# A change to a kernel

A Trainium2 kernel in raw Bass. Each change is traced through the code before it is run; then its result is given, and at the end why.

## The inputs

From the reference program:

~~~python
kernel_name = 'mk_cond_seq_d4_seqx_r4_98c09a'
~~~

The reference program's inputs, by name, type and shape:

~~~text
x: float32 [2, 1024, 256]
cond_1024: float32 [2, 256]
L0_cond_attention_weights: float32 [256, 16]
L0_cond_temperature: float32 [1, 1, 16]
L0_cond_values: float32 [256, 16, 64]
L0_cond_operator: float32 [1024, 256]
L0_cond_ff1: float32 [512, 256]
L0_cond_ff1_bias: float32 [1, 1, 256]
L0_cond_ff2: float32 [256, 256]
L0_cond_ff2_bias: float32 [1, 1, 256]
L0_cond_ln_gamma: float32 [256]
L0_cond_ln_beta: float32 [256]
L1_cond_norm1_w: float32 [256]
L1_cond_film1_w: float32 [256, 512]
L1_cond_film1_b: float32 [512]
L1_cond_q_w: float32 [256, 256]
L1_cond_q_b: float32 [256]
L1_cond_k_w: float32 [256, 256]
L1_cond_k_b: float32 [256]
L1_cond_v_w: float32 [256, 256]
L1_cond_v_b: float32 [256]
L1_cond_proj_w: float32 [256, 256]
L1_cond_proj_b: float32 [256]
L1_cond_norm2_w: float32 [256]
L1_cond_film2_w: float32 [256, 512]
L1_cond_film2_b: float32 [512]
L1_cond_mlp_w1: float32 [256, 1024]
L1_cond_mlp_b1: float32 [1024]
L1_cond_mlp_w2: float32 [1024, 256]
L1_cond_mlp_b2: float32 [256]
L2_cond_ln_g: float32 [256]
L2_cond_ln_b: float32 [256]
L2_cond_Wg: float32 [256, 256]
L2_cond_bg: float32 [256]
L2_cond_Wb: float32 [256, 256]
L2_cond_bb: float32 [256]
L2_cond_Wqkv: float32 [768, 256]
L2_cond_bqkv: float32 [768]
L2_cond_Wp: float32 [256, 256]
L2_cond_bp: float32 [256]
L2_cond_W1: float32 [1024, 256]
L2_cond_b1: float32 [1024]
L2_cond_W2: float32 [256, 1024]
L2_cond_b2: float32 [256]
L3_cond_W_ada: float32 [256, 256]
L3_cond_b_ada: float32 [256]
L3_cond_ln1_g: float32 [256]
L3_cond_ln1_b: float32 [256]
L3_cond_Wqkv: float32 [3072, 256]
L3_cond_qn_g: float32 [64]
L3_cond_qn_b: float32 [64]
L3_cond_kn_g: float32 [64]
L3_cond_kn_b: float32 [64]
L3_cond_Wout: float32 [256, 1024]
L3_cond_mlp_g: float32 [256]
L3_cond_mlp_b: float32 [256]
L3_cond_Wgate: float32 [8, 256]
L3_cond_fc1s: float32 [8, 1024, 256]
L3_cond_b1s: float32 [8, 1024]
L3_cond_fc2s: float32 [8, 256, 1024]
L3_cond_b2s: float32 [8, 256]
~~~

## The kernel

This version passes the check below. Parts that the changes do not touch are left out, as marked.

~~~python
from contextlib import ExitStack
import concourse.bass as bass
from concourse import mybir
F32 = mybir.dt.float32
BF16 = mybir.dt.bfloat16
F32R = mybir.dt.float32r
U32 = mybir.dt.uint32
I32 = mybir.dt.int32
ALU = mybir.AluOpType
ACT = mybir.ActivationFunctionType
AX = mybir.AxisListType
P = 128
B, S, D = 2, 1024, 256
T = B * S // P
TB = S // P
KF = D // P
C = 512
NC = B * S // C
TC = C // P
H = 16
# ... lines 21 to 27 left out
    def sem(self, name):
        self.held.append(self.nc.alloc_semaphore(name=name))
        return self.held[-1]
# ... lines 31 to 44 left out
    def sb(self, name, shape, dt=F32):
        return self.ctx.enter_context(self.nc.sbuf_tensor(f"{self.name}_{name}", shape, dt))
    def ps(self, name, shape=(P, C), dt=F32):
        return self.ctx.enter_context(self.nc.psum_tensor(f"{self.name}_{name}", list(shape), dt))
    def sem(self, name):
        return self.sems.sem(f"{self.name}_{name}")
# ... lines 51 to 93 left out
class LaterGains:
    HD = 64
# ... lines 96 to 190 left out
class CentredWeights:
    HD = 64
    NQ = 3 * H * 64
# ... lines 194 to 197 left out
        self.sums = 0
# ... lines 199 to 212 left out
    def pool_centre(self, pool, k, between):
        turned, after = between
# ... lines 215 to 229 left out
        for i in range(3):
# ... lines 231 to 233 left out
            hi, lo = (self.g[n][:, k * self.NQ + i * 2 * C:k * self.NQ + (i + 1) * 2 * C] for n in ("w3hi", "w3lo"))
# ... lines 235 to 237 left out
def layer0(nc, sems, g, x, w, w1, w2, w3, nt):
    EPS_ATT, EPS_LN = 1e-30, 1e-6
    FT = H * 64 // P
    with Stage(nc, sems, "l0") as s:
        X, xT = g["X"], g["xT"]
        aw = s.sb("aw", [P, KF, H])
        val = [s.sb(f"val_{n}", [P, KF, H * 64], F32R) for n in ("hi", "lo")]
        op = [s.sb(f"op_{n}", [P, FT, D], F32R) for n in ("hi", "lo")]
# ... lines 246 to 253 left out
        cp = [s.sb(f"csum_{n}", [P, KF, C], F32R) for n in ("hi", "lo")]
# ... lines 255 to 262 left out
        ap = [s.sb(f"aT_{n}", [P, 3, C], F32R) for n in ("hi", "lo")]
# ... lines 264 to 271 left out
        bank = [s.ps(f"bank{i}") for i in range(8)]
        film = Film(s, g, w1, bank[6:8])
        later = LaterGains(s, g, w2, w3, film, bank[6:8])
# ... lines 275 to 380 left out
        def _(act):
# ... lines 382 to 395 left out
            for b in range(B):
                act.wait_ge(attmax, b + 1)
                for c in range(S // C):
                    act.activation(att[:, b * S + c * C:b * S + (c + 1) * C], scores[b * 2 + c][0:H, :], ACT.Exp,
                                   bias=nbias[:, b:b + 1], scale=temp[:, 0:1]).then_inc(attexp, 1)
                if b == 0:
# ... lines 402 to 405 left out
                    for m in range(KF):
                        act.activation(hbias[:, m, :], bank[3][:, m * B:(m + 1) * B], ACT.Identity,
                                       bias=b1[:, m:m + 1]).then_inc(vecd, 1)
# ... lines 409 to 569 left out
        def _(dve):
# ... lines 571 to 603 left out
            PIECES = 4
# ... lines 605 to 695 left out
class NormTurn:
# ... lines 697 to 759 left out
    def act_scale(self, act, c):
        b = c * C // S
        for kf in range(KF):
            act.wait_ge(self.turned, c * KF + kf + 1)
            act.activation(self.out[:, c % self.bufs, kf, :], self.banks[kf][:, :], ACT.Identity,
                           bias=self.shift[:, kf, b:b + 1], scale=self.gain[:, kf, b:b + 1]).then_inc(self.ready, 1)
# ... lines 766 to 807 left out
def layer1_qkv(nc, sems, g, w, norm):
    with Stage(nc, sems, "l1qkv") as s:
        full, vf = s.sb("qk", [P, 2 * KF, C]), s.sb("v", [P, TC, D])
# ... lines 811 to 819 left out
        bank = [s.ps(f"bank{i}") for i in range(8)]
        nt = norm.attach(s, g["gain"][:, 0], g["shift"][:, 0], g["ident"], bank[0:2])
        chain0, inverse0, root0, gained0, done0 = (s.sem(f"l0_{n}") for n in ("chain", "inverse", "root", "gained", "done"))
        loaded, scaled, qks, qkc, vs, vc, qkh, qkl, vh, vl = (s.sem(n) for n in (
# ... lines 824 to 834 left out
        def _(act):
# ... lines 836 to 846 left out
            def qk(c):
                for n, (bias, sc) in enumerate(((bqs, SC), (bk, 1.0))):
                    for m in range(KF):
# ... lines 850 to 852 left out
                        act.activation(full[:, n * KF + m, :], bank[2 + n * KF + m][:, :], ACT.Identity,
                                       bias=bias[:, m:m + 1], scale=sc).then_inc(qkc, 1)
# ... lines 855 to 903 left out
        def _(dve):
# ... lines 905 to 925 left out
            def values(c):
                for i in range(2 * KF):
                    dve.wait_ge(qkc, c * 4 + i + 1)
                    dve.tensor_copy(qk_part(0, c, i), full[:, i, :]).then_inc(qkh, 1)
                if c == 0:
                    dve.wait_ge(bvd, 1)
                for t in range(TC):
                    dve.wait_ge(vs, c * 2 + t // 2 + 1)
                    if c >= 1:
                        dve.wait_ge(vl, (c - 1) * TC + t + 1)
                    dve.tensor_tensor(vf[:, t, :], bank[6 + t // 2][:, (t % 2) * D:(t % 2 + 1) * D],
                                      bv[:, :], ALU.add).then_inc(vc, 1)
                for t in range(TC):
                    dve.wait_ge(vc, c * TC + t + 1)
# ... lines 940 to 948 left out
        def _(pool):
            for c in range(NC):
                for i in range(2 * KF):
                    pool.wait_ge(qkh, c * 4 + i + 1)
                    pool.tensor_tensor(qk_part(1, c, i), full[:, i, :], qk_part(0, c, i).bitcast(F32),
                                       ALU.subtract).then_inc(qkl, 1)
                for t in range(TC):
                    tt = c * TC + t
                    pool.wait_ge(vh, tt + 1)
                    pool.tensor_tensor(g["vp"][1][:, tt, :], vf[:, t, :], g["vp"][0][:, tt, :].bitcast(F32),
                                       ALU.subtract).then_inc(vl, 1)
def layer1_attention(nc, sems, g, w, nt):
    with Stage(nc, sems, "l1att") as s:
# ... lines 962 to 964 left out
        pT = [s.sb(f"pT_{n}", [P, 4, TB, P], F32R) for n in ("hi", "lo")]
# ... lines 966 to 969 left out
        (loaded, xbs, scores, maxes, exps, filled, his, emptied, outs, added, inverse) = (s.sem(n) for n in (
# ... lines 971 to 1024 left out
        def _(dve):
            def empty(t):
                for half in range(2):
                    dve.wait_ge(his, 2 * t + half + 1)
                    dve.tensor_tensor(place(1, t, half), ring[half][:, :].rearrange("p (k q) -> p k q", k=TC),
                                      place(0, t, half).bitcast(F32), ALU.subtract).then_inc(emptied, 1)
# ... lines 1031 to 1052 left out
        def _(act):
            def high(t):
                if t >= 4:
                    act.wait_ge(outs, t - 3)
                for half in range(2):
                    act.wait_ge(filled, 2 * t + half + 1)
                    act.activation(place(0, t, half), ring[half][:, :].rearrange("p (k q) -> p k q", k=TC),
                                   ACT.Copy).then_inc(his, 1)
            for t in range(T + 1):
                if t >= 1:
                    high(t - 1)
                if t < T:
# ... lines 1065 to 1067 left out
                    act.activation(prob[:, t % 2, :], score[t % 2][:, :], ACT.Exp, bias=nmax[:, t:t + 1],
# ... lines 1069 to 1071 left out
def layer1_mlp(nc, sems, g, w, w2nd, norm, nxt):
    F = 4 * D // P
    with Stage(nc, sems, "l1mlp") as s:
# ... lines 1075 to 1079 left out
        yp = [s.sb(f"y_{n}", [P, 2, F, C], F32R) for n in ("hi", "lo")]
        w1p = [s.sb(f"w1_{n}", [P, KF, 4 * D], F32R) for n in ("hi", "lo")]
        w2p = [s.sb(f"w2_{n}", [P, F, D], F32R) for n in ("hi", "lo")]
        xp = [s.sb(f"x_{n}", [P, 2, KF, C], F32R) for n in ("hi", "lo")]
        bank = [s.ps(f"bank{i}") for i in range(8)]
# ... lines 1085 to 1108 left out
        def _(pool):
            pool.wait_ge(loaded, 32)
            for c in range(NC):
                if c >= 2:
                    pool.wait_ge(downs, (c - 1) * 2)
                for j in range(F):
                    n = c * F + j
                    pool.wait_ge(yhs, n + 1)
                    pool.tensor_tensor(yp[1][:, c % 2, j, :], y[:, n % 4, :], yp[0][:, c % 2, j, :].bitcast(F32),
                                       ALU.subtract).then_inc(yls, 1)
# ... lines 1119 to 1121 left out
        def _(act):
            def high(quads):
                for q in quads:
                    src, hi, lo = quarters[q]
                    if q >= 2:
                        act.wait_ge(wloaded[q // 4], 16)
                    act.activation(hi, src, ACT.Copy).then_inc(whs, 1)
# ... lines 1129 to 1133 left out
            for c in range(NC):
# ... lines 1135 to 1137 left out
                for j in range(F):
# ... lines 1139 to 1144 left out
                    act.activation(y[:, n % 4, :], bank[2 + n % 4][:, :], ACT.Gelu, bias=b1[:, j:j + 1]).then_inc(upc, 1)
# ... lines 1146 to 1183 left out
        def _(dve):
            def split(c):
# ... lines 1186 to 1190 left out
                for kf in range(KF):
                    dve.wait_ge(xhs, c * KF + kf + 1)
                    dve.tensor_tensor(xp[1][:, c % 2, kf, :], nt.out[:, c % 2, kf, :], xp[0][:, c % 2, kf, :].bitcast(F32),
                                      ALU.subtract).then_inc(xls, 1)
# ... lines 1195 to 1200 left out
            def low(quads, made):
                for q in quads:
                    src, hi, lo = quarters[q]
                    dve.wait_ge(whs, q + 1)
                    dve.tensor_tensor(lo, src, hi.bitcast(F32), ALU.subtract).then_inc(made, 1)
# ... lines 1206 to 1231 left out
def load_head_part(sp, tiles, parts, n, part, hd, loaded):
    (K, Q), (q, k) = tiles, parts
    p_, c = divmod(part, 2)
# ... lines 1235 to 1237 left out
class Heads:
    LAG = 4
    N = B * H
    LOADS = 8
    def __init__(self, s, parts, V, out, ident, hd, vscale, tiles, pending):
# ... lines 1243 to 1245 left out
        self.vs = s.sb("vs", [P, 2, TB, hd])
# ... lines 1247 to 1255 left out
        self.stored = [s.sem(f"stored{i}") for i in range(2)]
# ... lines 1257 to 1265 left out
    def sp_program(self, sp):
# ... lines 1267 to 1271 left out
        def load_v(n):
            b, at = n // H, n % H * self.hd
            self.need(sp, self.outs, n - 1)
            sp.dma_start(self.vs[:, n % 2, :, :],
                         self.V[b, :, :, at:at + self.hd].rearrange("k p c -> p k c")).then_inc(self.vloaded[n % 2], 16)
        def store(n):
            sp.wait_ge(self.ocopied, n + 1)
            for c in range(2):
                sp.dma_start(self.out[n, :, c * C:(c + 1) * C],
                             self.osb[c * self.hd:(c + 1) * self.hd, n % 2, :]).then_inc(self.stored[n % 2], 16)
        load_v(0)
        for sem, value in self.pending:
            sp.wait_ge(sem, value)
        for n in range(self.N + 2):
# ... lines 1286 to 1289 left out
            if n >= 2:
                store(n - 2)
            if 0 <= n - self.PREFETCH < NC // B * self.side.LOADS:
                if n == self.PREFETCH:
                    for u in range(2):
                        sp.wait_ge(self.stored[u], 16 * H)
                self.side.sp_load(sp, *divmod(n - self.PREFETCH, self.side.LOADS))
        for u in range(2):
            sp.wait_ge(self.stored[u], 16 * self.N)
    def pe_program(self, pe):
        def score(g):
            n, t = divmod(g, TB)
            u = n % 2
            if t == 0:
                self.need(pe, self.loaded[u], (n // 2 + u) * 16 * self.LOADS)
# ... lines 1305 to 1324 left out
        def mix(n, kk):
# ... lines 1326 to 1330 left out
            for c in range(2):
                mm = pe.matmul(self.ob[c * self.hd:(c + 1) * self.hd, :], self.vs[:, n % 2, kk, :],
# ... lines 1333 to 1335 left out
        for g in range(0, TB * self.N + self.LAG + TB, 2):
# ... lines 1337 to 1341 left out
            n, kk = divmod(g - self.LAG - TB, TB)
# ... lines 1343 to 1347 left out
    def empty(self, eng, g, half):
        if not 0 <= g < TB * self.N:
            return
        n, t = divmod(g, TB)
# ... lines 1352 to 1381 left out
    def act_program(self, act):
        def ocopy(n):
            act.wait_ge(self.outs, n + 1)
            self.need(act, self.stored[n % 2], 32 * (n // 2))
            act.activation(self.osb[:, n % 2, :], self.ob[:, :], ACT.Copy).then_inc(self.ocopied, 1)
        def exponents(g):
# ... lines 1388 to 1391 left out
            act.activation(self.prob[:, q, :], self.score[g % 2][:, :], ACT.Exp, bias=self.nmax[:, q:q + 1],
                           accum_out=self.total[:, q:q + 1]).then_inc(self.exps, 1)
        for g in range(0, TB * self.N + self.LAG + TB + 2, 2):
            self.empty(act, g - self.LAG, 0)
            n, k = divmod(g - self.LAG - 2 * TB, TB)
# ... lines 1397 to 1410 left out
def load_pair(sp, tiles, parts, m, hd, loaded):
    (K, Q), (q, k) = tiles, parts
    for h in range(2):
        n, r = 2 * m + h, 64 * h
        sp.dma_start(Q[r:r + 2 * hd, :].bitcast(F32), q[n, :, :, :].rearrange("p d s -> (p d) s")).then_inc(loaded, 16)
        sp.dma_start(K[r + hd:r + 3 * hd, :].bitcast(F32), k[n, :, :, :].rearrange("p d s -> (p d) s")).then_inc(loaded, 16)
        sp.dma_start(Q[r + 2 * hd:r + 3 * hd, :].bitcast(F32), q[n, 0, :, :]).then_inc(loaded, 16)
        sp.dma_start(K[r:r + hd, :].bitcast(F32), k[n, 0, :, :]).then_inc(loaded, 16)
class NarrowPairs:
# ... lines 1420 to 1422 left out
    EARLY = 2
    LOADS = 8
# ... lines 1425 to 1427 left out
    def __init__(self, s, parts, V, out, ident, hd, vscale, tiles, pending, later):
        self.V, (self.out, self.sums), self.hd, self.vscale = V, out, hd, vscale
# ... lines 1430 to 1432 left out
        self.vs = s.sb("vs", [P, self.SLOTS, 2, TB, self.mw])
# ... lines 1434 to 1439 left out
        self.score = [s.ps(f"score{i}") for i in range(3)]
        self.ob = s.ps("out")
        self.loaded = [s.sem(f"loaded{i}") for i in range(self.SLOTS)]
        self.stored = [s.sem(f"stored{i}") for i in range(2)]
        (self.constants, self.staged, self.rowsums, self.maxes, self.high, self.split, self.turned, self.shifted,
         self.scores, self.exps, self.mixed, self.ocopied) = (s.sem(n) for n in (
# ... lines 1446 to 1452 stand in the diff
    def there(self, m):
        return 0 <= m < self.N
    def ahead(self, m, k):
        return (m + 1, k + 4) if k < 4 else (m + 2, k - 4)
    def part(self, mr, phase, i):
        return (1 - phase, i, 2 * phase + i) if mr < self.N else (1 - i, phase, 2 * phase + i)
    TURNS = range(-2, B * H // 2 + 1)
    def sp_program(self, sp):
        hd = self.hd
        def load(m):
            u = m % self.SLOTS
            self.need(sp, self.scores, 4 * TB * (m - self.SLOTS + 1))
            load_pair(sp, (self.K[u], self.Q[u]), (self.q, self.k), m, hd, self.loaded[u])
        def store(m):
            o = m % 2
            sp.wait_ge(self.ocopied, m + 1)
            for h in range(2):
                for c in range(2):
                    r = self.mw * (2 * h + c)
                    sp.dma_start(self.out[2 * m + h, :, c * C:(c + 1) * C], self.osb[r:r + hd, o, :]).then_inc(self.stored[o], 16)
            sp.dma_start(self.sums[2 * m:2 * m + 2, :].rearrange("a (c w) -> (a c) w", w=C),
                         self.osb[hd:P:self.mw, o, :]).then_inc(self.stored[o], 16)
# ... lines 1475 to 1482 left out
        self.second_load(sp)
        self.last_store(sp)
        for sem, value in self.pending:
            sp.wait_ge(sem, value)
        self.side.sp_load(sp, 0)
        for m in self.TURNS:
# ... lines 1489 to 1493 left out
            if self.there(m - 1):
                store(m - 1)
# ... lines 1496 to 1501 left out
            if m == self.N - 4:
                sp.wait_ge(self.staged, self.N)
                for u in range(2):
                    sp.wait_ge(self.stored[u], 16 * self.STORES * self.N // 4)
# ... lines 1506 to 1509 left out
        for u in range(2):
            sp.wait_ge(self.stored[u], 16 * self.STORES * self.N // 2)
    def pe_program(self, pe):
        def row(m, t, h, c):
            u, r = m % self.SLOTS, 64 * h
# ... lines 1515 to 1522 stand in the diff
            if c == 1:
                mm.then_inc(self.rowsums, 1)
        def ahead_of_scores(t, h, c):
            r = 64 * h
            pe.matmul(self.score[2 - 2 * h][:, :], self.Q[0][r:r + self.SPLIT, t * P:(t + 1) * P],
# ... lines 1528 to 1536 left out
        def mix(m, k, part):
# ... lines 1538 to 1544 left out
            for h in range(2):
                for c in range(2):
                    r = self.mw * (2 * h + c)
                    mm = pe.matmul(self.ob[r:r + self.mw, at:at + w], self.vs[:, m % self.SLOTS, h, k, :],
# ... lines 1549 to 1572 left out
    def dve_program(self, dve):
        for m in self.TURNS:
            for k in range(TB):
# ... lines 1576 to 1585 left out
                if tr == TB - 1:
# ... lines 1587 to 1592 left out
                    dve.tensor_tensor(parts[:, :, 1, :], nm, parts[:, :, 0, :].bitcast(F32), ALU.subtract).then_inc(self.split, 1)
# ... lines 1594 to 1609 left out
    def act_program(self, act):
        def ocopy(m):
            act.wait_ge(self.mixed, TB * (m + 1))
            self.need(act, self.stored[m % 2], 16 * self.STORES * (m // 2))
            act.activation(self.osb[:, m % 2, :], self.ob[:, :], ACT.Copy).then_inc(self.ocopied, 1)
        for sem, value in self.pending:
# ... lines 1616 to 1633 left out
    def pool_program(self, pool):
        for u in range(self.SLOTS):
            pool.memset(self.vs[:, u, :, :, :], 1.0 / self.vscale).then_inc(self.constants, 1)
        for m in range(self.N):
# ... lines 1638 to 1644 left out
            for h in range(2):
                ins = pool.tensor_copy(self.vs[:, m % self.SLOTS, h, :, 0:self.hd], self.V[:, 2 * m + h, :, :])
            ins.then_inc(self.staged, 1)
        for c in range(NC // B):
            self.tokens.pool_shift(pool, c)
def layer2_qkv(nc, sems, g, w, norm):
    HD = D // H
    with Stage(nc, sems, "l2qkv") as s:
# ... lines 1653 to 1659 stand in the diff
        NW, NX = KF * 3 * D, 2 * KF * C
        free = g["w3hi"][:, :], g["w3lo"][:, :]
        wparts = [f[:, 0:NW] for f in free]
        wparts = [x.rearrange("p (k c m) -> p k c m", k=KF, c=3) for x in wparts]
# ... lines 1664 to 1671 stand in the diff
            for n in range(4):
                qk, m = divmod(n, KF)
                for part, (src, made) in enumerate(((hi, his), (lo, los))):
                    sp.wait_ge(made, c * 4 + n + 1)
                    h0 = b * H + m * (P // HD)
                    sp.dma_start(g["q2k2"][qk][h0:h0 + P // HD, part, :, at:at + C],
# ... lines 1678 to 1696 stand in the diff
            for k in range(KF):
                pool.wait_ge(whs, k + 1)
                pool.tensor_tensor(wparts[1][:, k], wv_[:, k], wparts[0][:, k].bitcast(F32), ALU.subtract).then_inc(wls, 1)
            for u in range(NarrowPairs.SLOTS):
                nt.split_low(pool, u)
                pool.wait_ge(nt.split, (u + 1) * KF)
                for h in range(2):
                    pool.memset(g["l2K"][u][64 * h + 32:64 * h + 64, :].bitcast(F32), 1.0).then_inc(ones, 1)
                    pool.wait_ge(ones, 2 * u + h + 1)
        @block.scalar
        def _(act):
            nt.act_scale_parts(act, 0)
            for k in range(KF):
                act.activation(wparts[0][:, k], wv_[:, k], ACT.Copy).then_inc(whs, 1)
            def qk(c):
                for n in range(4):
                    i, m = divmod(n, KF)
# ... lines 1714 to 1721 stand in the diff
                if c + 1 < NC:
                    nt.act_scale_parts(act, c + 1)
                if c == 0:
                    nt.act_root(act, 3)
                qk(c)
        @block.tensor
        def _(pe):
            nt.pe_turn(pe, 0)
            for c in range(NC):
                if c == 0:
                    pe.wait_ge(nt.written, KF)
                if c + 1 < NC:
                    nt.pe_turn(pe, c + 1)
                if c >= 1:
                    pe.wait_ge(nt.split, (c + 1) * KF)
# ... lines 1737 to 1743 stand in the diff
                                           nt.out[:, c % 2, kf, :], start=kf == 0, stop=kf == KF - 1)
                            continue
                        for p_, (x, y) in enumerate(PASSES):
                            mm = pe.matmul(bank[2 + n][:, :], wparts[x][:, kf, i, m * P:(m + 1) * P],
                                           nt.parts[y][:, c % 2, kf, :], start=kf == 0 and p_ == 0,
                                           stop=kf == KF - 1 and p_ == 2)
                    mm.then_inc(sums, 1)
# ... lines 1751 to 1753 left out
                for t in range(TC):
                    if c >= 1 and t % 2 == 0:
                        pe.wait_ge(vc, (c - 1) * TC + t + 2)
# ... lines 1757 to 1761 left out
                    if t % 2:
                        mm.then_inc(vs, 1)
        @block.vector
        def _(dve):
            nt.dve_norm(dve, 1)
            nt.dve_stats(dve, 3)
            bv = br[:, 2:3 * D:3].rearrange("p (h d) -> p h d", h=H)
            def split(c):
                b = c * C // S
# ... lines 1771 to 1781 stand in the diff
                                      bank[6 + t // 2][:, (t % 2) * D:(t % 2 + 1) * D].rearrange("p (h d) -> p h d", h=H),
                                      bv, ALU.add).then_inc(vc, 1)
            for c in range(NC):
                if c + 2 < NC:
                    nt.dve_norm(dve, c + 2)
                split(c)
def heads_stage(nc, sems, g, name, form, parts, V, out, hd, vscale, side, tiles, pending, first=None, tokens=None, later=()):
    with Stage(nc, sems, name) as s:
        heads = form(s, parts, V, out, g["ident"], hd, vscale, tiles, pending, *later)
# ... lines 1791 to 1807 left out
class HeadsToTokens:
    J = H * 64 // P
    PIECES, LOADS = J * D // C, 4
# ... lines 1811 to 1815 left out
    def sp_load(self, sp, c, i):
        n = self.J // self.LOADS
# ... lines 1818 to 1820 left out
    def pool_split(self, pool, i):
# ... lines 1822 to 1824 left out
        pool.tensor_tensor(self.parts[1][:, at], self.wT[:, at], self.parts[0][:, at].bitcast(F32), ALU.subtract).then_inc(self.split, 1)
def project_out(nc, sems, g, name, o):
    J, W = o.J, 32
    with Stage(nc, sems, name) as s:
        X, ident = g["X"], g["ident"]
        parts = [s.sb(f"oT_{n}", [P, 2, J, C], F32R) for n in ("hi", "lo")]
# ... lines 1831 to 1834 left out
        bank = [s.ps(f"bank{i}") for i in range(4)]
        tb = [s.ps(f"turned{kf}") for kf in range(KF)]
        lgb = s.ps("logits")
        zeroed, padded, his, los, sums, added, turned, xcopied, lgs, kept, back = (s.sem(n) for n in (
            "gate_zeros", "gate_weights", "out_hi", "out_lo", "sums", "added", "x_turned", "x_copied", "logits_made", "logits_kept", "logits_turned"))
# ... lines 1840 to 1842 left out
        def _(sp):
            for c in range(NC // B, NC):
                sp.wait_ge(his, (c - 1) * J)
                sp.wait_ge(los, (c - 1) * J)
                for i in range(o.LOADS):
# ... lines 1848 to 1854 left out
        def _(act):
# ... lines 1856 to 1861 left out
            for c in range(NC):
                act.wait_ge(o.loaded[c], 16 * o.LOADS)
                if c >= 2:
                    act.wait_ge(sums, (c - 1) * 2)
                for j in range(J):
                    act.activation(parts[0][:, c % 2, j, :], o.raw[:, c % 2, j, :], ACT.Copy).then_inc(his, 1)
# ... lines 1868 to 1871 left out
        def _(pe):
# ... lines 1873 to 1886 left out
            for c in range(NC):
                for t in range(TC):
# ... lines 1889 to 1891 left out
                    for j in range(J):
                        if t == 0:
                            pe.wait_ge(los, c * J + j + 1)
# ... lines 1895 to 1897 left out
                    if t % 2:
                        mm.then_inc(sums, 1)
# ... lines 1900 to 1912 left out
        def _(dve):
            def low(c):
                for j in range(J):
                    dve.wait_ge(his, c * J + j + 1)
                    if c >= 2 and j == 0:
                        dve.wait_ge(sums, (c - 1) * 2)
                    dve.tensor_tensor(parts[1][:, c % 2, j, :], o.raw[:, c % 2, j, :], parts[0][:, c % 2, j, :].bitcast(F32),
                                      ALU.subtract).then_inc(los, 1)
# ... lines 1921 to 1942 left out
            for c in range(NC):
                for t in range(c * TC, (c + 1) * TC):
                    dve.wait_ge(sums, t // 2 + 1)
# ... lines 1946 to 1955 left out
class ResultsL2:
    HD, J = D // H, KF
    SB = H * S // P
    def __init__(self, sems, g, out, w):
        (self.out, self.total), self.g, self.w = out, g, w
        V = g["V2"]
        early = V[:, 0:H, :, :].rearrange("p n t d -> p (n t d)")
        late = g["w2qkvT"]
        self.oT = [[early[:, i * C:(i + 1) * C] for i in range(4)],
# ... lines 1965 to 1967 left out
        self.sl, self.inverted, self.kept = ([sems.sem(f"l2o_{n}{b}") for b in range(B)] for n in ("sums", "inverted", "inverses_kept"))
# ... lines 1969 to 1982 left out
    def sp_results(self, sp, b):
        sp.dma_start(self.g["l2_sums"][:, b, :], self.flat(self.total, b)).then_inc(self.sl[b], 16)
        for c in range(b * NC // B, (b + 1) * NC // B):
            n, at = P // self.HD, c * C % S
# ... lines 1987 to 1995 left out
    def sp_inverses(self, sp, b):
        sp.wait_ge(self.kept[b], 16)
        for c in range(b * NC // B, (b + 1) * NC // B):
            if b == 1:
                sp.wait_ge(self.divided, NC // B * self.J)
            n, at = P // self.HD, c * C % S
            for j in range(self.J):
                src = self.g["inverses"][b * H + j * n:b * H + (j + 1) * n, at:at + C]
                sp.dma_start(self.inv[:, c % (NC // B), j, :],
                             src.unsqueeze(1).broadcast_to([n, self.HD, C])).then_inc(self.inv_loaded[c], 16)
# ... lines 2006 to 2011 left out
class TokensL2:
# ... lines 2013 to 2055 left out
    def act_root(self, act, c):
        cs = slice(c * TC, (c + 1) * TC)
        act.wait_ge(self.inverse, c + 1 - self.nt.OWN)
        act.activation(self.rstd[:, cs], self.mv[:, cs, 1], ACT.Sqrt, bias=self.nt.eps_tile[:, 0:1]).then_inc(self.root, 1)
# ... lines 2060 to 2063 left out
    def dve_centre(self, dve, c, temp):
        for t in range(TC):
            tt = c * TC + t
            dve.scalar_tensor_tensor(temp(t), self.X[:, tt, :], self.mv[:, tt, 0:1],
                                     self.g["rgain2"][:, tt // TB, :], ALU.subtract, ALU.mult).then_inc(self.scaled, 1)
# ... lines 2069 to 2109 left out
class NormTurnParts(CarriedNorm):
# ... lines 2111 to 2120 left out
    def act_root(self, act, c):
        act.wait_ge(self.inverse, c + 1 - self.OWN)
        ts = slice(c * TC, (c + 1) * TC)
        act.activation(self.rstd[:, ts], self.mv[:, ts, 1], ACT.Sqrt, bias=self.eps_tile[:, 0:1]).then_inc(self.root, 1)
# ... lines 2125 to 2130 left out
    def attach(self, s, gain, shift, ident, banks, eps_tile):
        super().attach(s, gain, shift, ident, banks)
        self.eps_tile = eps_tile
        self.parts = [s.sb(f"norm_{n}", [P, self.bufs, KF, C], F32R) for n in ("hi", "lo")]
        return self
    def act_scale(self, act, c):
# ... lines 2137 to 2139 left out
        for kf in range(KF):
            act.wait_ge(self.turned, c * KF + kf + 1)
            for to, sem in ((self.out[:, c % self.bufs, kf, :], self.written), (self.parts[0][:, c % self.bufs, kf, :], self.ready)):
                act.activation(to, self.banks[kf][:, :], ACT.Identity, bias=self.shift[:, kf, b:b + 1],
                               scale=self.gain[:, kf, b:b + 1]).then_inc(sem, 1)
    def dve_split(self, dve, c):
        for kf in range(KF):
            dve.wait_ge(self.written, c * KF + kf + 1)
            dve.wait_ge(self.ready, c * KF + kf + 1)
            dve.tensor_tensor(self.parts[1][:, c % self.bufs, kf, :], self.out[:, c % self.bufs, kf, :],
                              self.parts[0][:, c % self.bufs, kf, :].bitcast(F32), ALU.subtract).then_inc(self.split, 1)
    def wait_split(self, eng, c):
        eng.wait_ge(self.split, (c + 1) * KF)
def layer3_qkv(nc, sems, g, w, o, l2, norm):
    HD, W = 64, H * 64
    OUT, LATER = {1: 2, 5: 3}, {2: 1, 7: 2, 11: 3}
    with Stage(nc, sems, "l3qkv") as s:
# ... lines 2157 to 2162 left out
        hi, lo = s.sb("hi", [P, 2, W], F32R), s.sb("lo", [P, 2, W], F32R)
# ... lines 2164 to 2167 left out
        full = s.sb("full", [P, 2, W])
        early = s.sem("first_head")
        (sums, copied, squared, vs, vc, ch, inverse, root, normed, turned, fulls, his, los) = (s.sem(n) for n in (
# ... lines 2171 to 2173 left out
        stored, vstored = [s.sem(f"stored{i}") for i in range(2)], [s.sem(f"v_stored{i}") for i in range(2)]
# ... lines 2175 to 2178 left out
        def _(sp):
# ... lines 2180 to 2182 left out
            for tt in range(T):
                b, at = tt // TB, tt % TB * P
                sp.wait_ge(vc, tt + 1)
                sp.dma_start(g["v3"][b, tt % TB, :, :], vsb[tt % 2]).then_inc(vstored[tt % 2], 16)
                for i in range(2):
                    for part, src, made in ((0, hi, his), (1, lo, los)):
                        sp.wait_ge(made, 2 * tt + i + 1)
                        sp.dma_start(g["q3k3"][i][part, b * H:(b + 1) * H, :, at:at + P].rearrange("(j a) d s -> (a d) j s", a=2),
                                     src[:, i, :].bitcast(F32).rearrange("p (j s) -> p j s", j=8)).then_inc(stored[i], 16)
                if tt == TB:
                    for i in range(2):
                        sp.wait_ge(stored[i], TB * 32)
                if TB < tt <= TB + 4:
                    load_head_part(sp, (g["k3first"], g["q3first"]), g["q3k3"], 0, tt - TB - 1, HD, early)
            sp.wait_ge(early, 8 * 16)
        @block.tensor
        def _(pe):
            def turn(tt, i):
                n = 2 * tt + i
                pe.wait_ge(normed, tt + 1)
                if n >= 1:
                    pe.wait_ge(fulls, n)
# ... lines 2205 to 2212 left out
            for tt in range(T):
# ... lines 2214 to 2216 left out
                for j in range(6):
                    i, half = divmod(j, 2)
                    if tt >= 1 and half == 0:
                        if i < 2:
                            pe.wait_ge(squared, (tt - 1) * 2 + i + 1)
                        else:
                            pe.wait_ge(vc, tt)
# ... lines 2224 to 2230 left out
                    if half:
                        mm.then_inc(sums if i < 2 else vs, 1)
                    if j == 0 and tt in LATER:
                        pe.wait_ge(fulls, 2 * (tt - 1))
                        nt.pe_turn(pe, LATER[tt])
                    if j == 1 and tt in OUT:
                        pe.wait_ge(vc, tt)
# ... lines 2238 to 2249 left out
        def _(act):
            nt.act_scale(act, 0)
            def round_hi(tt, i):
                act.wait_ge(fulls, 2 * tt + i + 1)
                if tt >= 1:
                    act.wait_ge(stored[i], tt * 32)
                act.activation(hi[:, i, :], full[:, i, :], ACT.Copy).then_inc(his, 1)
            for tt in range(T):
                if tt in LATER:
                    if LATER[tt] >= 2:
                        act.wait_ge(vs, (LATER[tt] - 1) * TC)
# ... lines 2261 to 2263 left out
                for i in range(2):
                    act.wait_ge(sums, tt * 2 + i + 1)
# ... lines 2266 to 2271 left out
                act.wait_ge(vs, tt + 1)
# ... lines 2273 to 2276 left out
                act.activation(vsb[tt % 2], sumb[2][:, :], ACT.Copy).then_inc(vc, 1)
# ... lines 2278 to 2280 left out
                act.activation(rstd[:, tt % 2, :], ss[:, tt % 2, :], ACT.Sqrt, bias=heps[:, 0:1], scale=1.0 / HD).then_inc(root, 1)
# ... lines 2282 to 2291 left out
        def _(dve):
# ... lines 2293 to 2297 left out
            def scaled(tt, i):
                dve.wait_ge(turned, 2 * (2 * tt + i + 1))
                if tt >= 1:
                    dve.wait_ge(los, 2 * (tt - 1) + i + 1)
                dve.tensor_scalar(full[:, i, :].rearrange("p (j h q) -> p j h q", j=8, h=2),
                                  tb[:, :].rearrange("p (h j q) -> p j h q", h=2, j=8), g["headln"][:, 2 * i:2 * i + 1],
                                  g["headln"][:, 2 * i + 1:2 * i + 2], ALU.mult, ALU.add).then_inc(fulls, 1)
# ... lines 2305 to 2340 left out
        def _(pool):
            pool.memset(heps[:, :], 1e-5).then_inc(epsd, 1)
            for tt in range(T):
# ... lines 2344 to 2346 left out
                for i in range(2):
                    if tt >= 1:
                        pool.wait_ge(stored[i], tt * 32)
                    pool.wait_ge(his, 2 * tt + i + 1)
                    pool.tensor_tensor(lo[:, i, :], full[:, i, :], hi[:, i, :].bitcast(F32), ALU.subtract).then_inc(los, 1)
class ExpertWeights:
# ... lines 2353 to 2358 left out
        self.w1T = [sb(f"moe_w1T_{n}", [P, 2, KF * 4 * D], F32R) for n in ("hi", "lo")]
        self.w2T = [sb(f"moe_w2T_{n}", [P, 2, F * D], F32R) for n in ("hi", "lo")]
# ... lines 2361 to 2373 left out
    def low(self, eng, e, m, q):
        eng.wait_ge(self.high[m], e * self.QW + q + 1)
        eng.tensor_tensor(self.place(1, e, m, q), self.raw(e, m, q), self.place(0, e, m, q).bitcast(F32),
                          ALU.subtract).then_inc(self.split[m], 1)
# ... lines 2378 to 2383 left out
def layer3_experts(nc, sems, g, w, out, ew):
# ... lines 2385 to 2390 left out
    with Stage(nc, sems, "choose") as s:
        X, ident = g["X"], g["ident"]
        bank = [s.ps(f"bank{i}") for i in range(6)]
# ... lines 2394 to 2417 left out
        (exped, summed, normed, made, ch, counts, cntd, gturned, posd, ohd, picked, vald,
         stored, split, rounded) = (s.sem(n) for n in (
# ... lines 2420 to 2427 left out
        gp = [s.sb(f"gT_{n}", [P, 2, KF, CAP], F32R) for n in ("hi", "lo")]
        res = spare[:, 1, :].rearrange("p (u h d) -> p u h d", u=2, h=CT)
        yp = [s.sb(f"y_{n}", [P, 2, F, CAP], F32R) for n in ("hi", "lo")]
# ... lines 2431 to 2438 left out
        def _(sp):
# ... lines 2440 to 2442 left out
            sp.dma_start(ov, X[:, :, :]).then_inc(stored, 16)
# ... lines 2444 to 2446 left out
            sp.dma_start(g["tokn"].rearrange("(t p) d -> p t d", p=P), xn[:, :, :]).then_inc(stored, 16)
# ... lines 2448 to 2451 left out
            sp.wait_ge(stored, 32)
# ... lines 2453 to 2460 left out
        def _(pool):
# ... lines 2462 to 2489 left out
            pool.tensor_tensor(rest[:, :, :], gate[:, :, :], vv[:, :, :, 2], ALU.subtract).then_inc(split, 1)
# ... lines 2491 to 2493 left out
            pool.tensor_tensor(rest[:, :, :], rest[:, :, :], vv[:, :, :, 3], ALU.subtract).then_inc(split, 1)
# ... lines 2495 to 2515 left out
            pool.wait_ge(stored, 32)
# ... lines 2517 to 2599 left out
        def _(act):
            act.wait_ge(exped, 1)
            act.activation(lg[:, :, :], lg[:, :, :], ACT.Exp).then_inc(exped, 1)
            for t in range(T):
                act.activation(xn[:, t, :], X[:, t, :], ACT.Identity, bias=nmean[:, t:t + 1],
# ... lines 2605 to 2609 left out
            def tokens(e):
# ... lines 2611 to 2614 left out
                for kf in range(KF):
                    for to, sem in ((gT[:, e % 2, kf, :], gts), (gp[0][:, e % 2, kf, :], ghs)):
                        act.activation(to, tb[:, kf * CAP:(kf + 1) * CAP], ACT.Identity,
                                       bias=g["mlpb"][:, kf:kf + 1], scale=g["mlpg"][:, kf:kf + 1]).then_inc(sem, 1)
            tokens(0)
            act.wait_ge(bl, 16 * 2 * E)
            for e in range(E):
                for q in range(PAIRS):
                    act.wait_ge(ups, e * PAIRS + q + 1)
                    for j in (2 * q, 2 * q + 1):
# ... lines 2625 to 2627 left out
                        act.activation(y[:, j, :], up_sum, ACT.Gelu_apprx_tanh, bias=b1[:, e, j:j + 1]).then_inc(gelus, 1)
                        if e >= 2 and j == 0:
                            act.wait_ge(downs, e - 1)
                        act.activation(yp[0][:, e % 2, j, :], up_sum, ACT.Gelu_apprx_tanh,
                                       bias=b1[:, e, j:j + 1]).then_inc(yhs, 1)
# ... lines 2633 to 2640 left out
        def _(dve):
# ... lines 2642 to 2648 left out
            dve.tensor_tensor(lg[:, :, :], lv, mx[:, :].unsqueeze(2).broadcast_to([P, T, E]), ALU.subtract).then_inc(exped, 1)
# ... lines 2650 to 2718 left out
            def tokens(e):
                for kf in range(KF):
# ... lines 2721 to 2724 left out
                    dve.tensor_tensor(gp[1][:, e % 2, kf, :], gT[:, e % 2, kf, :], gp[0][:, e % 2, kf, :].bitcast(F32),
                                      ALU.subtract).then_inc(gls, 1)
# ... lines 2727 to 2739 left out
            for e in range(E):
                if e >= 2:
                    dve.wait_ge(downs, e - 1)
                for q in range(PAIRS):
                    for j in (2 * q, 2 * q + 1):
                        dve.wait_ge(gelus, e * F + j + 1)
                        dve.wait_ge(yhs, e * F + j + 1)
                        dve.tensor_tensor(yp[1][:, e % 2, j, :], y[:, j, :], yp[0][:, e % 2, j, :].bitcast(F32),
                                          ALU.subtract).then_inc(yls, 1)
# ... lines 2749 to 2777 left out
def build(nc, d, out):
# ... lines 2779 to 2784 left out
    with ExitStack() as always:
        def sb(ctx, name, shape, dt=F32):
            g[name] = ctx.enter_context(nc.sbuf_tensor(name, shape, dt))
# ... lines 2788 to 2801 left out
        g["q2k2"] = [dram(n, (B * H, 2, D // H, S)) for n in ("l2_q", "l2_k")]
# ... lines 2803 to 2808 left out
        with ExitStack() as layer2:
# ... lines 2810 to 2827 left out
            with Semaphores(nc) as sems, ExitStack() as c:
                with ExitStack() as c2:
                    for name, shape in (("qp", [P, KF, B * S]), ("kp", [P, KF, B * S]), ("vp", [P, T, D])):
                        g[name] = [c2.enter_context(nc.sbuf_tensor(f"l1_{name}_{n}", shape, F32R)) for n in ("hi", "lo")]
# ... lines 2832 to 2834 left out
            with ExitStack() as weights3:
# ... lines 2836 to 2838 left out
                with Semaphores(nc) as sems:
                    with ExitStack() as qkv3:
                        sb(qkv3, "w3hi", [P, KF * 3 * H * 64], F32R)
                        sb(qkv3, "w3lo", [P, KF * 3 * H * 64], F32R)
                        with ExitStack() as c:
                            sb(c, "V2", [P, B * H, TB, D // H])
                            sb(c, "n4", [P, TC * D + 22 * T])
                            with ExitStack() as pairs:
                                for n in ("l2K0", "l2K1", "l2Q0", "l2Q1"):
                                    sb(pairs, n, [P, S], F32R)
                                g["l2K"] = [g["l2K0"], g["l2K1"], g["q3first"][:, 0, :], g["q3first"][:, 1, :]]
                                g["l2Q"] = [g["l2Q0"], g["l2Q1"], g["k3first"][:, :, :].rearrange("p a c -> p (a c)")]
                                layer2_qkv(nc, sems, g, w[2], norm3)
                                first = ResultsL2(sems, g, o2, w[2])
                                norm4 = NormTurnParts(sems, g["n4"], g["X"], 1e-5, True, "l3qkv_norm")
# ... lines 2854 to 2860 stand in the diff
                        sb(weights3, name, shape, dt)
                    o = HeadsToTokens(sems, g, o3)
                    heads_stage(nc, sems, g, "l3h", Heads, g["q3k3"], g["v3"], o3, 64, 1.0, lambda s: o,
                                (g["k3first"], g["q3first"]), g["l3_pending"])
                    project_out(nc, sems, g, "l3o", o)
        with Semaphores(nc) as sems:
# ... lines 2867 to 2885 left out
~~~

## The check

Each version is built for the chip and then run in the instruction-level simulator with its race detector on. The run must end, and the outputs must be finite and agree with the reference within bounds. A version can fail by a data race, a semaphore race, a deadlock, NaN or inf, wrong values, a read of memory that it has not written, or a refusal by the build. The simulator fills memory that was never written with NaN and refuses most reads of bytes that still belong to an earlier tile.

## Change 1, to the kernel above

~~~diff
--- before.py
+++ after.py
@@ -1446,7 +1446,7 @@
              "v_constants", "v_staged", "row_scores", "maxima", "maxima_hi", "maxima_lo", "maxima_turned",
              "shift_in_stack", "scores", "exps", "mixed", "out_copied"))
         self.q, self.k = parts
-        self.second_load, self.last_store, self.second_pair = later
+        self.second_load, self.last_store, self.first_pair, self.second_pair = later
     def need(self, eng, sem, value):
         if value > 0:
             eng.wait_ge(sem, value)
@@ -1515,8 +1515,8 @@
             if c == 0:
                 if t == 0:
                     self.need(pe, self.loaded[u], (m // self.SLOTS + (u >= self.EARLY)) * 16 * self.LOADS)
-                    if m == 1:
-                        pe.wait_ge(self.second_pair, 16 * self.LOADS)
+                    if m < self.EARLY:
+                        pe.wait_ge((self.first_pair, self.second_pair)[m], 16 * self.LOADS)
                 self.need(pe, self.maxes, (TB * m + t) * 2 + h - 1)
             mm = pe.matmul(self.rowb[h][:, c * C:(c + 1) * C], self.Q[u][r:r + self.SPLIT, t * P:(t + 1) * P],
                            self.K[u][r:r + self.SPLIT, c * C:(c + 1) * C], start=True, stop=True)
@@ -1653,7 +1653,6 @@
         X, V, wT = g["X"], g["V2"], g["w2qkvT"]
         wv_ = wT[:, :].rearrange("p (k m c) -> p k c m", k=KF, c=3)
         bc, br = g["bc2"], g["br2"]
-        full = s.sb("full", [P, 2, 4, C])
         hi, lo = s.sb("hi", [P, 2, 4, C], F32R), s.sb("lo", [P, 2, 4, C], F32R)
         ones, early, second = s.sem("k_ones"), s.sem("first_pair"), s.sem("second_pair")
         bank = [s.ps(f"bank{i}") for i in range(8)]
@@ -1664,8 +1663,7 @@
         xparts = [f[:, NW:NW + NX].rearrange("p (u k c) -> p u k c", u=2, k=KF) for f in free]
         whs, wls = s.sem("weights_hi"), s.sem("weights_lo")
         nt = norm.attach(s, g["gain2"], g["shift2"], g["ident"], bank[0:2], xparts)
-        sums, fulls, his, los, vs, vc = (s.sem(n) for n in (
-            "qk_sum", "qk_full", "qk_hi", "qk_lo", "v_sum", "v_copied"))
+        sums, his, los, vs, vc = (s.sem(n) for n in ("qk_sum", "qk_hi", "qk_lo", "v_sum", "v_copied"))
         stored = [s.sem(f"stored{i}") for i in range(2)]
         def store(sp, c):
             b, at = c * C // S, c * C % S
@@ -1678,19 +1676,20 @@
                                  src[:, c % 2, n, :].bitcast(F32)).then_inc(stored[c % 2], 16)
         def second_pair(sp):
             load_pair(sp, (g["l2K"][1], g["l2Q"][1]), g["q2k2"], 1, HD, second)
-        g["l2_second_load"], g["l2_last_store"] = second_pair, lambda sp: store(sp, NC - 1)
-        g["l2_second_pair"] = second
+        def last_stores(sp):
+            for c in range(NC - 2, NC):
+                store(sp, c)
+        g["l2_second_load"], g["l2_last_store"] = second_pair, last_stores
+        g["l2_first_pair"], g["l2_second_pair"] = early, second
         block = s.block()
         @block.sync
         def _(sp):
-            for c in range(NC - 1):
-                if c == NC // B:
-                    for u in range(2):
-                        sp.wait_ge(stored[u], 8 * 16)
-                    sp.wait_ge(ones, 2)
-                    load_pair(sp, (g["l2K"][0], g["l2Q"][0]), g["q2k2"], 0, HD, early)
+            for c in range(NC // B):
                 store(sp, c)
-            sp.wait_ge(early, 8 * 16)
+            for u in range(2):
+                sp.wait_ge(stored[u], 8 * 16)
+            sp.wait_ge(ones, 2)
+            load_pair(sp, (g["l2K"][0], g["l2Q"][0]), g["q2k2"], 0, HD, early)
         g["l2_pending"] = [(stored[u], NC // 2 * 8 * 16) for u in range(2)]
         @block.gpsimd
         def _(pool):
@@ -1714,8 +1713,9 @@
                     act.wait_ge(sums, c * 4 + n + 1)
                     if n == 0 and c >= 2:
                         act.wait_ge(los, (c - 1) * 4)
-                    act.activation(full[:, c % 2, n, :], bank[2 + n][:, :], ACT.Identity,
-                                   bias=bc[:, m, i:i + 1]).then_inc(fulls, 1)
+                        act.wait_ge(stored[c % 2], 8 * 16)
+                    act.activation(hi[:, c % 2, n, :], bank[2 + n][:, :], ACT.Identity,
+                                   bias=bc[:, m, i:i + 1]).then_inc(his, 1)
             for c in range(NC):
                 if c >= 1:
                     act.wait_ge(vs, c * 2)
@@ -1737,7 +1737,7 @@
                 for n in range(4):
                     i, m = divmod(n, KF)
                     if c >= 1:
-                        pe.wait_ge(fulls, (c - 1) * 4 + n + 1)
+                        pe.wait_ge(los, (c - 1) * 4 + n + 1)
                     for kf in range(KF):
                         if c == 0:
                             mm = pe.matmul(bank[2 + n][:, :], wv_[:, kf, i, m * P:(m + 1) * P],
@@ -1771,11 +1771,10 @@
                 if c >= 2:
                     dve.wait_ge(stored[c % 2], 8 * 16)
                 for n in range(4):
-                    dve.wait_ge(fulls, c * 4 + n + 1)
-                    dve.tensor_copy(hi[:, c % 2, n, :], full[:, c % 2, n, :]).then_inc(his, 1)
+                    i, m = divmod(n, KF)
                     dve.wait_ge(his, c * 4 + n + 1)
-                    dve.tensor_tensor(lo[:, c % 2, n, :], full[:, c % 2, n, :], hi[:, c % 2, n, :].bitcast(F32),
-                                      ALU.subtract).then_inc(los, 1)
+                    dve.scalar_tensor_tensor(lo[:, c % 2, n, :], bank[2 + n][:, :], bc[:, m, i:i + 1],
+                                             hi[:, c % 2, n, :].bitcast(F32), ALU.add, ALU.subtract).then_inc(los, 1)
                 for t in range(TC):
                     dve.wait_ge(vs, c * 2 + t // 2 + 1)
                     dve.tensor_tensor(V[:, b * H:(b + 1) * H, (c * TC + t) % TB, :],
@@ -2854,7 +2853,7 @@
                                 tokens = TokensL2(sems, g, first, norm4)
                                 heads_stage(nc, sems, g, "l2h", NarrowPairs, g["q2k2"], g["V2"], o2, D // H, D ** -0.5,
                                             lambda s: CentredWeights(s, g, w[3]), (g["l2K"], g["l2Q"]), g["l2_pending"], first, tokens,
-                                            ((g["l2_second_load"], g["l2_last_store"], g["l2_second_pair"]),))
+                                            ((g["l2_second_load"], g["l2_last_store"], g["l2_first_pair"], g["l2_second_pair"]),))
                             layer3_qkv(nc, sems, g, w[3], first, tokens, norm4)
                     for name, shape, dt in (("o3T", [P, 2, H * 64 // P, C], F32), ("w3o_hi", [P, H * 64 // P * D], F32R),
                                             ("w3o_lo", [P, H * 64 // P * D], F32R)):
~~~

### Trace

1. Diff, hunk by hunk.
- `NarrowPairs.__init__`: `later` has four members, adding `first_pair`.
- `row`: PE waits on `first_pair` for m=0 and `second_pair` for m=1, each at 128.
- `layer2_qkv`: `full`, [P,2,4,512] fp32, is removed. It took 2\*4\*512\*4 = 16384 bytes per partition, ahead of `hi` and `lo` (16384 each).
- Semaphores: `fulls` goes.
- SP: the block stores only chunks 0 and 1, then loads pair 0 without waiting for it. `last_stores` stores chunks 2 and 3 from the next stage.
- ACT writes `hi[:, c % 2, n]` from `bank[2+n]` and increments `his`. It gains a `stored` wait.
- PE waits on `los` instead of `fulls` before rewriting a bank.
- DVE forms `lo` by `scalar_tensor_tensor` from the bank, `bc` and `hi`.
- `build`: passes the extra tuple member.

2. Are the new operands legal and the values right? ACT computes sum + bias, rounded into F32R `hi`. DVE computes (bank + bc) - hi. It has one PSUM tensor, one SBUF tensor and a [P,1] pointer scalar. The Trainium skill's PSUM page allows a VectorE instruction only one PSUM tensor input; this one has exactly one. `lo` and `hi` are in SBUF. `divmod(n, KF)` gives (0,0), (0,1), (1,0), (1,1), the same i and m as in ACT. The values equal the old split apart from fp32 rounding.

3. Can two engines meet on bank 2+n? For c=0, n=0, ACT reads bank 2 after `sums` >= 1, and DVE reads it after `his` >= 1. ACT is then on bank 3. For c=1, PE waits `los` >= 1, which comes after both reads. For c=3, n=3, it waits `los` >= 12, and the twelfth increment is chunk 2, n=3. `pe.wait_ge(los, (c - 1) * 4 + n + 1)` closes this.

4. Is `hi` reused safely inside the stage? At c=2 ACT waits `los` >= 4 and `stored[0]` >= 128. Store 0 issues 4\*2 = 8 DMAs, hence 128. At c=3 it waits `los` >= 8 and `stored[1]` >= 128. Store 2 cannot add to `stored[0]` before `his` for chunk 2, which follows that wait, so 128 has one meaning. DVE's own `stored` wait still covers `lo`.

5. Does the new order hang? SP stores 0 and 1 with waits up to `his`/`los` 8. PE at c=1 needs `los` 1 to 4, which DVE makes before its V waits. ACT at c=2 needs store 0 and at c=3 store 1, which wait for no `his` or `los` of chunk 2. `ones` >= 2 comes from Pool's slot 0 memsets, after a split of chunk 0. No cycle appears in the printed lines.

6. Is pair 0 in place before its first reader? Its load has 8 DMAs of 16, 128 in all. PE's `row` at m=0, t=0, c=0 now waits 128 on it. The old slot wait is zero for m=0, as `(0 + 0) * 16 * LOADS`. Later readers such as `ahead_of_scores` are issued on PE, and the maxima chain follows from rows. The exact order of the first turn is left out. The wait on the first row closes what is shown.

7. Does the DRAM side hold? Pairs 0 and 1 are heads 0 to 3 of batch 0, whose columns come from chunks 0 and 1. SP waited both `stored` values at 128 before the first load. Batch 1 comes from chunks 2 and 3. SP waits `pending`, 256 on each semaphore, before its turns, which closes the loads that follow.

8. Who owns the bytes of `hi` and `lo` while `last_stores` reads them? They belong to stage `l2qkv`, whose context closes before `heads_stage` opens `l2h`. Between the two stand `ResultsL2`, `NormTurnParts` and `TokensL2`, built from `sems` and existing tensors; no new SBUF context is printed for them. Thus `l2h` starts allocating from the base where `l2qkv` started.
Take that base as 0. Old layout: `full` 0..16383, `hi` 16384..32767, `lo` 32768..49151. The only late store was chunk 3, reading `hi[:,1]` at 24576..32767 and `lo[:,1]` at 40960..49151. The first 24576 bytes were free of late DMA readers.
New layout: `hi` 0..16383, `lo` 16384..32767. The late stores read both halves of both, so all of 0..32767 is live until `stored` reaches 256 on both.

9. Which `l2h` writer may touch that range early? Pool's program opens with
`pool.memset(self.vs[:, u, :, :, :], 1.0 / self.vscale)`
and no wait before it. ACT has `for sem, value in self.pending`, and SP has one after the stores, but neither orders Pool. `vs` is [P, SLOTS, 2, 8, mw]. Four output groups over 128 partitions give mw = 32, and three Q tiles point to SLOTS = 3, so 3\*2\*8\*32\*4 = 24576 bytes.

10. Where is `vs`? Three lines before it are left out, though `mw` and the K/Q tiles must also be set by then, leaving little room for an allocation. If `vs` is the first tensor it covers 0..24575. That fits exactly below the old late reader at 24576. In the new layout it covers all of `hi` and `lo[:,0]`. To clear the range, it would have to start at 32768 or above, which would need a large hidden allocation before it. At 0, chunk 2's store reads `hi[:,0]` (0..8191) and chunk 3's reads `hi[:,1]` (8192..16383), while Pool writes 1/vscale there.

11. Could a stage boundary order them? A join of the engines at the block's end would come before both: the stores are issued by SP inside the `l2h` program, after `second_load`. Pool's memset is in the same program and waits on none of them. No printed wait leads from `stored` to the memset. The removed `full` had been the cushion under the early tensors.

12. Is DVE also exposed? Its early maxima and shift tensors in `l2h` now depend on `first_pair`, and that load does not depend on stores 2 and 3. Their placement is left out, so this is only a second possible collision.

13. Weighing: PSUM use, counts and operands close. The fault met first is the unordered Pool memset of `vs` against the DMA reads of `hi`/`lo` by `last_stores`. It rests on `vs` lying low in the stage, which the byte fit supports but left-out lines do not prove. Overwritten values would also be wrong, but the race detector should report the unordered access first. The forecast is a data race.

Verdict before the run: it fails with a data race (chance of passing: 23 in 100).

### Result

The version failed with a data race.

~~~text
RaceCondition: Single-core race (core 0)
READ(l2qkv_hi) without proper synchronization with prior op WRITE(l2h_vs) which is Pool instruction #210, but this READ is only synchronized with Pool instructions through #209. The current op is SDMA packets on HWDGE queue of SP (qSPDynamicHW) engines 0,1,2,3,4,5,6,7 (#103 on engine 0).
Prior Instruction I-10790 :  PL Memset out=[dt.float32@l2h_vs_set:[[2048, 128], [1, 512]]] mode=Const constant=1098907648  update:S[l2h_v_constants]++1
Current Instruction I-5362 :  SP DMACopy wait:S[l2qkv_qk_hi]>=11 out=[dt.float32@l2_k_set+524288:[[32768, 8], [1024, 16], [1, 512]]] in=[dt.float32@l2qkv_hi_set+1024:[[4096, 128], [1, 1], [1, 512]]] queue=qSPDynamicHW mode=Copy oob_is_err=True cce_op=AluOpType.bypass single_packet=False ant_dge_precooked=False  update:S[l2qkv_stored0]+=16
~~~

## Trying a fix

Steps 9 to 11 found it: Pool #210 is the `l2h_vs` memset, ordered only through #209, against I-5362 reading `l2qkv_hi` at element 1024, chunk 2, n=2, `l2qkv_qk_hi`>=11. Pool must wait for `pending`; so must DVE, for step 12's likely second collision.

~~~diff
--- before.py
+++ after.py
@@ -1572,4 +1572,6 @@
                     self.tokens.pe_out(pe, 1, self.rowb[1], step - 2, step - 1)
     def dve_program(self, dve):
+        for sem, value in self.pending:
+            dve.wait_ge(sem, value)
         for m in self.TURNS:
             for k in range(TB):
@@ -1633,4 +1635,6 @@
                                        ACT.Exp).then_inc(self.exps, 1)
     def pool_program(self, pool):
+        for sem, value in self.pending:
+            pool.wait_ge(sem, value)
         for u in range(self.SLOTS):
             pool.memset(self.vs[:, u, :, :, :], 1.0 / self.vscale).then_inc(self.constants, 1)
~~~

Each `stored` semaphore reaches 256 only after both its chunks have been read, so the memsets and DVE's later writes follow every late read of `hi` and `lo`. `last_store` needs only counts made in the previous stage, so no cycle shows. ACT and SP already wait for `pending`. The remaining risk is a writer in a left-out line ahead of these programs, or a hidden fault around the early load of pair 0. Chance of passing: 80 in 100.

The patched version passed the check.

The pass confirms that Pool's wait cures the reported race; the patched version was not run on a chip. "Pool must wait" is too strong, since keeping `vs` clear of the source would also do. "so must DVE" guesses at left-out placement, and no run tested that hunk alone. It may add more order than needed: it holds DVE's first turns until the stores of chunks 2 and 3 have completed.

## Why change 1 failed

The rule, from the message and the code, is that freed bytes which an SP DMA is still reading, or has still to read, need a wait before a compute engine rewrites them. Before the change `full` lay below the source, and chunk 2's store was issued in its own stage.

A chip would be exposed too: the Trainium skill's architecture page says engines synchronise only through semaphores, so the memset could replace q/k data before the DMA reads them.

The trace in hindsight. Deciding and holding: step 8's new layout, step 9's point that Pool opens with no wait, and step 11.

Step 9 is false: "3\*2\*8\*32\*4 = 24576 bytes" is 6144. The message gives a row of 2048 elements, 8192 bytes, and 512 per slot, so four slots.

Step 10 is false: `vs` "covers 0..24575" and "fits exactly"; it spans 8192 bytes. The memset's operand has no offset, so it is slot 0, 2048 bytes, and it meets the n=2 read at bytes 4096 to 6143 of `hi`. With `hi` at the base, `vs` starts more than 2048 bytes above it, not at 0, and something is allocated before it. Step 13's "byte fit" falls with it.

Step 8 overstates: "The first 24576 bytes were free of late DMA readers". Chunk 3's was the only store issued from `l2h`, but the old block issued chunk 2's store, which reads `hi[:,0]`, with no printed wait for its completion, so only the 16384 bytes of `full` were surely free.

Placement of `vs` rested on left-out lines; the result settles the overlap. Step 12's second collision stays open: the message does not name it, and the patched version orders DVE behind the stores as well, so its pass cannot show whether that collision existed.

To carry over. When a change moves DMA stores of a closing stage into the next stage, or removes a tensor allocated below their source, list the next stage's early writers that are not ordered behind those stores, whether they wait on nothing or only on something else, and check that the source bytes lie clear of them or that a wait on the stores comes first.
